# A change to a kernel

A Trainium2 kernel in raw Bass. Each change is traced through the code before it is run; then its result is given, and at the end why.

## The inputs

From the reference program:

~~~python
kernel_name = 'mk_seq_postln_d1_jaxref_r8_5bcde5'
_drawn_inputs = setup_inputs
def setup_inputs(seed: int=0):
    np.random.seed(seed)
    _w = jnp.asarray
    def _L0_attn_setup():
        import jax, jax.numpy as jnp
        import numpy as np
        HEADS = 64
        DIM_HEAD = 64
        SCALE = DIM_HEAD ** (-0.5)
        EPS = 1e-06
        key = jax.random.key(seed)
        ks = jax.random.split(key, 6)
        b, s, dim = (2, 512, 128)
        inner = HEADS * DIM_HEAD
        std = 0.02
        return {'x': jax.random.normal(ks[0], (b, s, dim), dtype=jnp.float32), 'Wq': jax.random.normal(ks[1], (dim, inner), dtype=jnp.float32) * std, 'Wk': jax.random.normal(ks[2], (dim, inner), dtype=jnp.float32) * std, 'Wv': jax.random.normal(ks[3], (dim, inner), dtype=jnp.float32) * std, 'Wo': jax.random.normal(ks[4], (inner, dim), dtype=jnp.float32) * std, 'bo': jnp.zeros((dim,), dtype=jnp.float32)}
    _L0_attn_in = _L0_attn_setup()
    def _L0_ffn_setup():
        import jax, jax.numpy as jnp
        import numpy as np
        BLOCK = 16
        _GRID = jnp.array([0.0, 0.5, 1.0, 1.5, 2.0, 3.0, 4.0, 6.0], dtype=jnp.float32)
        _MID = jnp.array([0.25, 0.75, 1.25, 1.75, 2.5, 3.5, 5.0], dtype=jnp.float32)
        def fp4_quant_dequant(x):
            shape = x.shape
            xb = x.reshape(shape[:-1] + (shape[-1] // BLOCK, BLOCK))
            scale = jnp.max(jnp.abs(xb), axis=-1, keepdims=True) / 6.0
            scale = jnp.maximum(scale, jnp.float32(1e-12))
            xn = xb / scale
            idx = jnp.searchsorted(_MID, jnp.abs(xn))
            q = _GRID[idx] * jnp.sign(xn) * scale
            return q.reshape(shape)
        def fp4_linear(x, w):
            xq = fp4_quant_dequant(x)
            wq = fp4_quant_dequant(w)
            return jnp.einsum('bsk,nk->bsn', xq, wq)
        key = jax.random.key(seed)
        k1, k2, k3, k4 = jax.random.split(key, 4)
        H, I = (128, 352)
        x = jax.random.normal(k1, (4, 512, H), dtype=jnp.float32)
        w_gate = jax.random.normal(k2, (I, H), dtype=jnp.float32) * 0.02
        w_up = jax.random.normal(k3, (I, H), dtype=jnp.float32) * 0.02
        w_down = jax.random.normal(k4, (H, I), dtype=jnp.float32) * 0.02
        return {'x': x, 'w_gate': w_gate, 'w_up': w_up, 'w_down': w_down}
    _L0_ffn_in = _L0_ffn_setup()
    _d = {'L0_attn_x': _L0_attn_in['x'], 'L0_attn_Wq': _L0_attn_in['Wq'], 'L0_attn_Wk': _L0_attn_in['Wk'], 'L0_attn_Wv': _L0_attn_in['Wv'], 'L0_attn_Wo': _L0_attn_in['Wo'], 'L0_attn_bo': _L0_attn_in['bo'], 'L0_ffn_w_gate': _L0_ffn_in['w_gate'], 'L0_ffn_w_up': _L0_ffn_in['w_up'], 'L0_ffn_w_down': _L0_ffn_in['w_down']}
    _x0 = _d['L0_attn_x']
    _d['L0_attn_x'] = jax.random.normal(jax.random.fold_in(jax.random.key(seed), 1), (32, 256, 128), dtype=_x0.dtype)
    del _x0
    return _d
def setup_inputs(seed=0):
    import zlib
    import numpy as np
    out = dict(_drawn_inputs(seed))
    spreads = {'L0_attn_bo': (0.0, 0.1)}
    factors = {'L0_attn_Wk': 5.071, 'L0_ffn_w_gate': 5.777, 'L0_ffn_w_up': 5.683, 'L0_ffn_w_down': 5.703}
    for name, (base, spread) in spreads.items():
        noise = np.random.default_rng([zlib.crc32(name.encode()), seed]).standard_normal(out[name].shape)
        drawn = base * np.exp(spread * noise) if base else spread * noise
        out[name] = jnp.asarray(drawn.astype(out[name].dtype))
    for name, factor in factors.items():
        out[name] = (out[name] * factor).astype(out[name].dtype)
    return out
~~~

## The kernel

This version passes the check below. Parts that the changes do not touch are left out, as marked.

~~~python
from contextlib import ExitStack
from dataclasses import dataclass
import concourse.bass as bass
from concourse import mybir
F32 = mybir.dt.float32
BF16 = mybir.dt.bfloat16
I32 = mybir.dt.int32
ALU = mybir.AluOpType
ACT = mybir.ActivationFunctionType
AX = mybir.AxisListType
P = 128
DIM = 128
HEADS = 64
DH = 64
HALF = DH // 2
T = 128
S = T // 2
VW = HALF + 1
PW = 2 * VW
VS = 36
FFN = 352
BLK = 16
EPS_NORM = 1e-6
EPS_LN = 1e-5
SCALE = DH ** -0.5
EC = 8
NC = HALF // EC
G = 8
NG = S // G
# ... lines 30 to 35 left out
NE = HALF // EB
NR = 4
# ... lines 38 to 40 left out
USES = ([("v", c) for c in range(NC)] + [("k", c) for c in range(NC)]
        + [u for c in range(NC) for u in (("q", c), ("out", 2 * c), ("out", 2 * c + 1))])
# ... lines 43 to 48 left out
class Turn:
# ... lines 50 to 54 left out
    def is_(self, n):
        return self.n == n
# ... lines 57 to 69 left out
    def attend(self): return self.live(1)
    @property
    def mid(self): return self.live(2)
# ... lines 73 to 75 left out
    def end(self): return self.live(4)
def attention_ffn(nc, x, wq, wk, wv, wo, bo, w_gate, w_up, w_down, out):
# ... lines 78 to 81 left out
    with ctx:
        def sb(name, shape, dt=F32):
            return ctx.enter_context(nc.sbuf_tensor(name, shape, dt))
        def sem(name):
            return ctx.enter_context(nc.semaphore(name))
        w_kvq = {k: sb(f"w_{k}", [P, 2, HALF * P], BF16) for k in "kvq"}
        w_o = sb("w_o", [P, 2, HALF * DIM], BF16)
        w_gu = sb("w_gu", [P, 2 * FFN])
        w_dn = sb("w_dn", [P, 3, DIM])
        k_acc = sb("k_acc", [P, EC * T])
        ks = sb("ks", [P, T])
        q32 = sb("q32", [P, QR, EC * T])
        q_nat = sb("q_nat", [P, 2 * 2 * HALF * S], BF16)
        q_bd = sb("q_bd", [P, 2 * 2 * DH * S], BF16)
        v_st = [sb(f"v_st{i}", [P, 2 * 2 * S * VS], BF16) for i in range(2)]
        o_st = [sb(f"o_st{i}", [P, 2 * 2 * S * HALF], BF16) for i in range(2)]
        swap = sb("swap", [P, 2 * S * VS], BF16)
        o32 = sb("o32", [P, OR, G * DH])
        nrm = sb("nrm", [P, NR, G])
        rec = sb("rec", [P, NR, G])
        xT = [sb(f"xT{i}", [P, 2, T], BF16) for i in range(2)]
        x_in = sb("x_in", [T, DIM])
        x_res = sb("x_res", [T, DIM])
        bo_b = sb("bo_b", [P, DIM])
# ... lines 106 to 112 stand in the diff
        sig, h = (sb(v, [T, FFN]) for v in ("sig", "h"))
        hsc = sb("hsc", [T, 2, FFN // BLK])
        hqT = sb("hqT", [P, 3, T])
        x1b = [sb(f"x1b{i}", [T, DIM]) for i in range(2)]
# ... lines 117 to 123 stand in the diff
        H = TB1[:, 0:FFN]
        Y = TB0[:, 0:DIM]
        def slot_cols(u):
            k = 2 * SLOT[u]
            return ps[:, k:k + 2, :].rearrange("p b (e t) -> p (b e) t", t=P)
        qbd = q_bd[:, :].rearrange("p (l k c m s) -> p l k c m s", l=2, k=NK, c=2, s=SB)
        qmat = q_bd[:, :].rearrange("p (l k m s) -> p l k m s", l=2, k=NK, s=SB)
        qnat = q_nat[:, :].rearrange("p (l a k e s) -> p l a k e s", l=2, a=2, k=NK, s=SB)
        vst = [v[:, :].rearrange("p (l b s e) -> p l b s e", l=2, b=2, s=S) for v in v_st]
        ost = [o[:, :].rearrange("p (l f b s e) -> p l f b s e", l=2, f=NE, b=2, e=EB) for o in o_st]
        omat = [o[:, :].rearrange("p (l f t e) -> p l f t e", l=2, f=NE, e=EB) for o in o_st]
        wmat = {k: w_kvq[k][:, :, :].rearrange("p l (e m) -> p l e m", m=P) for k in "kvq"}
        womat = w_o[:, :, :].rearrange("p l (e n) -> p l e n", n=DIM)
# ... lines 137 to 141 left out
        split_src = {k: stage[k].rearrange("p (h i d) -> p i h d", h=2, i=HALF) for k in "kvq"}
        s_wload = {k: sem(f"s_wload_{k}") for k in "kvqo"}
        s_whi = {k: sem(f"s_whi_{k}") for k in "kvqo"}
        s_wlo = {k: sem(f"s_wlo_{k}") for k in "kvqo"}
        s_fload, s_dload, s_const, s_consts, s_wstep, s_wquant, s_wT, s_ffnw, s_iota, s_clear = (
            sem(f"s_{v}") for v in "fload dload const consts wstep wquant wT ffnw iota clear".split())
        s_x = sem("s_x")
        s_xps = sem("s_xps")
        s_xhi, s_xlo = sem("s_xhi"), sem("s_xlo")
        s_done = {k: sem(f"s_done_{k}") for k in ("k", "v", "q", "out")}
        s_read = {k: sem(f"s_read_{k}") for k in ("k", "v", "q", "out")}
        s_kfirst = sem("s_kfirst")
        s_tree = sem("s_tree")
        s_ksps, s_ks = sem("s_ksps"), sem("s_ks")
        s_vhi, s_qhi, s_qlo = sem("s_vhi"), sem("s_qhi"), sem("s_qlo")
        s_vswap, s_qbd = sem("s_vswap"), sem("s_qbd")
        s_qstay, s_qstay_p = sem("s_qstay_act"), sem("s_qstay_pool")
        s_nrm, s_rec = sem("s_nrm"), sem("s_rec")
        s_ohi, s_olo, s_oswap = sem("s_ohi"), sem("s_olo"), sem("s_oswap")
        (s_xres, s_xb, s_y, s_r1, s_st1, s_agg1, s_ve1, s_rs1, s_x1, s_xmax, s_xsc, s_xrs, s_xn, s_xm, s_xk, s_xt, s_xs,
# ... lines 162 to 169 stand in the diff
            if u == ("k", 0):
                return s_kfirst, it + 1
            return s_read[kind], (it - 1 if kind == "out" else it) * PER[kind] + (c if kind == "k" else c + 1)
        def wait_slot(pe, it, u):
            i = USES.index(u)
            for back in range(1, 3 * len(USES)):
                j = i - back
                w, wit = USES[j % len(USES)], it + j // len(USES)
                if SLOT[w] != SLOT[u]:
# ... lines 179 to 191 left out
        def _(sp):
            gu = gu_raw.rearrange("p (g q k) -> p g q k", g=2, k=DIM)
            sp.dma_start(x_in[:, :], x_t[0:T, :]).then_inc(s_x, 16)
            for g, w in enumerate((w_gate, w_up)):
                sp.dma_start(gu[0:WP, g], w.rearrange("(q p) k -> p q k", p=WP)).then_inc(s_fload, 16)
            for k, w in (("v", wv), ("k", wk), ("q", wq)):
                sp.dma_start(stage[k], w).then_inc(s_wload[k], 16)
            for j in range(2):
                sp.dma_start(stage["o"][j * HEADS:(j + 1) * HEADS, :],
                             wo.rearrange("(i j e) n -> j i (e n)", j=2, e=HALF)[j]).then_inc(s_wload["o"], 16)
            sp.dma_start(dn_raw, w_down).then_inc(s_dload, 16)
            sp.dma_start(bo_b[:, :], bo.partition_broadcast(P)).then_inc(s_store, 16)
            sp.wait_ge(s_xps, 1)
            sp.dma_start(x_in[:, :], x_t[T:2 * T, :]).then_inc(s_x, 16)
            osw = swap[0:64, 0:2 * S * HALF].rearrange("p (l f r) -> p l f r", l=2, f=NE)
            vsw = swap[64:128, :].rearrange("p (l e) -> p l e", l=2)
            o4 = [o[:, :].rearrange("p (l f b r) -> p l b f r", l=2, f=NE, b=2) for o in o_st]
            v4 = [v[:, :].rearrange("p (l b e) -> p l b e", l=2, b=2) for v in v_st]
            def move(blocks4, stage_, done, count, step):
                dst, src = ((stage_, blocks4[64:128, :, 0]), (blocks4[64:128, :, 0], blocks4[0:64, :, 1]),
                            (blocks4[0:64, :, 1], stage_))[step]
                if count:
                    sp.wait_ge(done, count)
                sp.dma_start(dst, src).then_inc(done, 16)
            def q_move(l, par):
                e = (1 - par) * HALF
# ... lines 218 to 232 stand in the diff
                    sp.wait_ge(s_read["v"], chunks)
                    move(v4[t.par], vsw, s_vswap, vm[0], 0)
                if t.mid:
                    move(o4[t.par], osw, s_oswap, om[1], 1)
                if t.front:
                    move(v4[t.par], vsw, s_vswap, vm[1], 1)
                if t.mid:
                    move(o4[t.par], osw, s_oswap, om[2], 2)
                if t.live(-2):
                    sp.wait_ge(s_xps, t.n + 2)
                    sp.dma_start(x_in[:, :], x_t[bass.ts(t.n + 2, T), :]).then_inc(s_x, 16)
                if t.mid:
                    if t.back:
                        sp.wait_ge(s_r1, t.b + 1)
                    sp.dma_start(x_res[:, :], x_t[bass.ts(t.m, T), :]).then_inc(s_xres, 16)
                if t.front:
                    move(v4[t.par], vsw, s_vswap, vm[2], 2)
                if t.end:
                    sp.wait_ge(s_yo, t.e + 1)
                    sp.dma_start(out_t[bass.ts(t.e, T), :], y_out[:, :]).then_inc(s_store, 16)
                if t.front:
                    if t.attend:
                        sp.wait_ge(s_done["out"], ((t.o + 1) * NG))
                    else:
                        sp.wait_ge(s_clear, 2)
                    sp.wait_ge(s_qhi, ((t.n + 1) * NC))
                    q_move(0, 0)
                    q_move(0, 1)
            run_tiles(iteration)
            sp.wait_ge(s_store, 16 * (NT + 1))
        @block.tensor
        def _(pe):
# ... lines 265 to 268 left out
            gq = gu_q.rearrange("p (g k) -> p g k", k=DIM)
# ... lines 270 to 273 left out
            def transpose_down_weights():
                pe.wait_ge(s_wquant, 2)
                for c, (k0, kn) in enumerate(DOWN):
                    last = nc.tensor.transpose(TB1[0:kn, c * DIM:(c + 1) * DIM], dn_q[:, k0:k0 + kn], ident[:, :])
# ... lines 278 to 282 left out
            def project(t, kind, c):
                if not t.front:
                    return
                if c == 0:
                    if kind == "v":
                        pe.wait_ge(s_xlo, t.n + 1)
                    if t.is_(0):
                        pe.wait_ge(s_wlo[kind], 1)
                wait_slot(pe, t.n, (kind, c))
                dst = slot_cols((kind, c))
                for e in range(EC):
                    last = three(dst[:, e, :], lambda l: wmat[kind][:, l, c * EC + e, :], lambda l: xT[t.par][:, l, :])
                last.then_inc(s_done[kind], 1)
            def out_group(t, g):
                if not t.attend:
# ... lines 298 to 304 left out
                dst = slot_cols(("out", g))
# ... lines 306 to 309 left out
                last.then_inc(s_done["out"], 1)
            def wo_part(t, i):
                if not t.mid:
# ... lines 313 to 321 left out
                for j in range(j0, j1):
                    for k, (lo, lw) in enumerate(((0, 0), (0, 1), (1, 0))):
                        last = nc.tensor.matmul(Y, omat[t.par][:, lo, j // EB, :, j % EB], womat[:, lw, j, :],
                                                start=(j == 0 and k == 0), stop=(j == HALF - 1 and k == 2))
                if j1 == HALF:
                    last.then_inc(s_y, 1)
            def x_transpose(t):
# ... lines 329 to 333 left out
                elif t.attend:
                    pe.wait_ge(s_ks, t.n)
                nc.tensor.transpose(TB0[:, 0:T], x_in[:, :], ident[:, :]).then_inc(s_xps, 1)
            def h_transpose(t):
                if t.end:
                    pe.wait_ge(s_hq, t.e + 1)
# ... lines 340 to 342 left out
            def down(t):
                if t.end:
                    pe.wait_ge(s_hqT, t.e + 1)
                    for c, (k0, kn) in enumerate(DOWN):
                        last = nc.tensor.matmul(DN, hqT[0:kn, c, :], w_dn[0:kn, c, :],
                                                start=(c == 0), stop=(c == len(DOWN) - 1))
                    last.then_inc(s_dn, 1)
            def k_sum(t):
                if t.front:
                    pe.wait_ge(s_tree, (t.n + 1) * 3)
# ... lines 353 to 357 left out
            def xq_transpose(t):
                if t.back:
                    pe.wait_ge(s_xq, t.b + 1)
                    if t.end:
# ... lines 362 to 371 left out
            def iteration(t):
                project(t, "v", 0)
                project(t, "v", 1)
                if t.is_(0):
# ... lines 376 to 384 left out
                if t.is_(1):
# ... lines 386 to 409 left out
        def _(act):
            act.wait_ge(s_consts, 1)
            nc.scalar.activation(warm[:, :], consts[:, 1:2], ACT.Sigmoid)
            act.wait_ge(s_xps, 1)
            nc.scalar.copy(xT[0][:, 0, :], TB1[:, 0:T]).then_inc(s_xhi, 1)
            def weight_hi(k):
                act.wait_ge(s_wload[k], 16)
                nc.scalar.activation(wmat[k][:, 0].rearrange("p e (h m) -> p e h m", h=2), split_src[k], ACT.Copy,
                                     scale=SCALE if k == "q" else 1.0).then_inc(s_whi[k], 1)
            weight_hi("v")
            weight_hi("k")
# ... lines 421 to 427 stand in the diff
            def down_weights():
                act.wait_ge(s_wT, 2)
                for c, (k0, kn) in enumerate(DOWN):
                    last = nc.scalar.copy(w_dn[0:kn, c, :], TB1[0:kn, c * DIM:(c + 1) * DIM])
                last.then_inc(s_ffnw, 1)
            def v_hi(t, c):
                if not t.front:
                    return
                if c == 0 and t.is_(0):
                    act.wait_ge(s_clear, 1)
                if c == 0 and t.is_(1):
                    act.wait_ge(s_clear, 3)
                act.wait_ge(s_done["v"], t.n * NC + c + 1)
                dst = vst[t.par][:, 0].rearrange("p b s e -> p (b s) e")[:, :, c * EC:(c + 1) * EC]
                nc.scalar.copy(dst, slot_cols(("v", c)).rearrange("p e t -> p t e")).then_inc(s_vhi, 1)
# ... lines 443 to 446 left out
            def k_first(t):
                if t.front:
                    act.wait_ge(s_done["k"], t.n * NC + 1)
                    if t.attend:
                        act.wait_ge(s_ksps, t.n)
                    nc.scalar.activation(k_acc[:, :].rearrange("p (e t) -> p e t", t=T), slot_cols(("k", 0)),
                                         ACT.Relu).then_inc(s_kfirst, 1)
            def q_stay(t, l, a):
                if not t.attend:
                    return
                if t.is_(1):
                    act.wait_ge(s_clear, 2)
                else:
                    act.wait_ge(s_done["out"], t.o * NG)
                act.wait_ge(s_qlo if l else s_qhi, t.n * NC)
                rows, e = slice(a * 64, a * 64 + 64), a * HALF
                nc.scalar.copy(qbd[rows, l, :, a, e:e + HALF, :].rearrange("p k e s -> p k (e s)"),
                               qnat[rows, l, a].rearrange("p k e s -> p k (e s)")).then_inc(s_qstay, 1)
            def hq_copy(t):
                if t.end:
                    act.wait_ge(s_hps, t.e + 1)
                    for i, (k0, kn) in enumerate(DOWN):
                        last = nc.scalar.copy(hqT[0:kn, i, :], TB1[0:kn, i * T:(i + 1) * T])
# ... lines 470 to 474 left out
            def x1_keep(t):
                if t.back:
                    act.wait_ge(s_x1, t.b + 1)
                    nc.scalar.copy(x1b[1 - t.par][:, :], x1[:, :]).then_inc(s_x1b, 1)
# ... lines 479 to 482 left out
            def q_hi(t, c):
                if not t.front:
                    return
                if c == 0 and t.attend:
                    act.wait_ge(s_qbd, t.n * 64)
                act.wait_ge(s_read["q"], t.n * NC + c + 1)
                src = q32[:, c % QR, :].rearrange("p (e a k s) -> p a k e s", a=2, k=NK, s=SB)
                for a in range(2):
                    last = nc.scalar.copy(qnat[:, 0, a, :, c * EC:(c + 1) * EC, :], src[:, a])
                last.then_inc(s_qhi, 1)
            def sigmoid(t):
                if t.back:
                    if t.end:
# ... lines 496 to 506 stand in the diff
                if g == 0 and t.is_(2):
                    act.wait_ge(s_wlo["o"], 1)
                if g == 0 and t.back:
                    act.wait_ge(s_y, t.b + 1)
                act.wait_ge(s_read["out"], t.o * NG + g + 1)
                src = o32[:, g % OR, :].rearrange("p (s b f e) -> p b f s e", b=2, f=NE, e=EB)
                for a in range(2):
                    last = nc.scalar.copy(ost[1 - t.par][:, 0, :, a, g * G:(g + 1) * G, :], src[:, a])
                last.then_inc(s_ohi, 1)
            def iteration(t):
# ... lines 517 to 549 stand in the diff
            return a.rearrange("p (b k) -> p b k", k=BLK)
        def per_block(a, like):
            return a.unsqueeze(2).to_broadcast([like.shape[0], like.shape[1] // BLK, BLK])
        @block.vector
        def _(dve):
            nc.vector.memset(consts[:, 0:1], -0.5)
# ... lines 556 to 561 stand in the diff
                steps[0] += 1
                ins.then_inc(s_wstep, 1)
                dve.wait_ge(s_wstep, steps[0])
            dve.wait_ge(s_consts, 1)
            def quantise(raw, q, np_):
                nb, w = raw.shape[1] // BLK, raw.shape[1]
                raw, q, sc, rs = raw[0:np_], q[0:np_], w_sc[0:np_, 0:nb], w_sc[0:np_, 64:64 + nb]
                link(nc.vector.tensor_reduce(sc, blocks(raw), AX.X, ALU.max, apply_absolute_value=True))
                link(nc.vector.tensor_scalar(sc, sc, 1.0 / 6.0, 1e-12, ALU.mult, ALU.max))
                link(nc.vector.reciprocal(rs, sc))
                link(nc.vector.scalar_tensor_tensor(out=blocks(raw), in0=blocks(raw), scalar=BELOW_ONE,
                                                    in1=per_block(rs, raw), op0=ALU.mult, op1=ALU.mult))
                link(nc.vector.tensor_tensor(q.bitcast(I32), raw.bitcast(I32),
                                             consts[0:np_, 2:3].bitcast(I32).to_broadcast([np_, w]), ALU.bitwise_and))
                link(nc.vector.scalar_tensor_tensor(out=q, in0=q, scalar=MAGIC_STEP,
                                                    in1=consts[0:np_, 3:4].to_broadcast([np_, w]), op0=ALU.mult, op1=ALU.add))
                link(nc.vector.tensor_tensor(raw, q, raw, ALU.add))
                link(nc.vector.tensor_tensor(q, raw, q, ALU.subtract))
                nc.vector.tensor_tensor(blocks(q), blocks(q), per_block(sc, raw), ALU.mult).then_inc(s_wquant, 1)
            dve.wait_ge(s_fload, 32)
# ... lines 582 to 588 stand in the diff
                    if k == "q":
                        last = nc.vector.scalar_tensor_tensor(out=lo, in0=split_src["q"][:, :, hh], scalar=SCALE, in1=hi,
                                                              op0=ALU.mult, op1=ALU.subtract)
# ... lines 592 to 597 stand in the diff
                quantise(dn_raw, dn_q, P)
            def k_add(t, c):
                if not t.front:
                    return
                dve.wait_ge(s_done["k"], t.n * NC + c + 1)
                if c == 1:
                    dve.wait_ge(s_kfirst, t.n + 1)
                else:
                    dve.wait_ge(s_read["k"], t.n * PER["k"] + c - 1)
                acc = k_acc[:, :]
                nc.vector.scalar_tensor_tensor(out=acc, in0=slot_cols(("k", c)).rearrange("p e t -> p (e t)"), scalar=0.0,
                                               in1=acc, op0=ALU.max, op1=ALU.add).then_inc(s_read["k"], 1)
            def k_fold(t, i):
                if not t.front:
                    return
                if i:
                    dve.wait_ge(s_tree, t.n * 3 + i)
# ... lines 615 to 617 left out
                nc.vector.tensor_tensor(k_acc[:, 0:w], k_acc[:, 0:w], k_acc[:, w:2 * w], ALU.add).then_inc(s_tree, 1)
            def v_lo(t, c):
                if not t.front:
                    return
                dve.wait_ge(s_vhi, t.n * NC + c + 1)
                hi, lo = (vst[t.par][:, l].rearrange("p b s e -> p (b s) e")[:, :, c * EC:(c + 1) * EC] for l in range(2))
                nc.vector.tensor_tensor(lo, slot_cols(("v", c)).rearrange("p e t -> p t e"), hi,
                                        ALU.subtract).then_inc(s_read["v"], 1)
            def x_lo(t):
                if t.more:
                    dve.wait_ge(s_xhi, t.n + 2)
                    nc.vector.tensor_tensor(xT[1 - t.par][:, 1, :], TB0[:, 0:T], xT[1 - t.par][:, 0, :],
                                            ALU.subtract).then_inc(s_xlo, 1)
            def q_scale(t, c):
                if not t.front:
                    return
                if c == 0:
                    dve.wait_ge(s_ks, t.n + 1)
                dve.wait_ge(s_done["q"], t.n * NC + c + 1)
                if not (t.is_(0) and c < QR):
                    dve.wait_ge(s_qlo, t.n * NC + c + 1 - QR)
                nc.vector.scalar_tensor_tensor(
# ... lines 640 to 650 stand in the diff
                    r = slice(g % NR, g % NR + count)
                    nc.vector.reciprocal(rec[:, r, :], nrm[:, r, :]).then_inc(s_rec, count)
            def scale_o(t, g):
                if not t.attend:
                    return
                i = t.o * NG + g + 1
                dve.wait_ge(s_rec, i)
                if not (t.is_(1) and g < OR):
                    dve.wait_ge(s_olo, i - OR)
                nc.vector.tensor_tensor(
                    o32[:, g % OR, :].rearrange("p (s b e) -> p s b e", b=2, e=HALF),
                    slot_cols(("out", g))[:, :, 0:PW].rearrange("p s (b e) -> p s b e", b=2)[:, :, :, 0:HALF],
                    rec[:, g % NR, :].unsqueeze(2).unsqueeze(3).to_broadcast([P, G, 2, HALF]),
                    ALU.mult).then_inc(s_read["out"], 1)
            def top_bits(dst, src, out_sem):
                nc.vector.tensor_tensor(dst.bitcast(I32), src.bitcast(I32),
                                        consts[:, 2:3].bitcast(I32).to_broadcast([P, src.shape[1]]),
                                        ALU.bitwise_and).then_inc(out_sem, 1)
            def normalise(dst, src, sc, out_sem):
                nc.vector.scalar_tensor_tensor(out=blocks(dst), in0=blocks(src), scalar=BELOW_ONE,
                                               in1=per_block(sc, src), op0=ALU.mult, op1=ALU.mult).then_inc(out_sem, 1)
            def residual_1(t):
                if t.back:
                    dve.wait_ge(s_xb, t.b + 1)
                    dve.wait_ge(s_y, t.b + 1)
                    nc.vector.tensor_tensor(r1[:, :], Y, x_res[:, :], ALU.add).then_inc(s_r1, 1)
# ... lines 677 to 683 left out
            def mean_1(t):
                if t.back:
                    nc.vector.bn_aggr(mv1[:, :], st1[:, :]).then_inc(s_agg1, 1)
            def x_one(t):
                if t.back:
                    dve.wait_ge(s_rs1, t.b + 1)
                    nc.vector.scalar_tensor_tensor(out=x1[:, :], in0=r1[:, :], scalar=mv1[:, 0:1],
                                                   in1=rs1[:, 0:1].to_broadcast([T, DIM]), op0=ALU.subtract,
                                                   op1=ALU.mult).then_inc(s_x1, 1)
# ... lines 693 to 697 left out
            def x_scale(t):
                if t.back:
                    dve.wait_ge(s_xmax, t.b + 1)
                    nc.vector.tensor_scalar(xsc[:, 0, :], xsc[:, 1, :], 1.0 / 6.0, 1e-12, ALU.mult,
# ... lines 702 to 714 left out
            def x_step(t):
                if t.back:
                    dve.wait_ge(s_xm, t.b + 1)
                    nc.vector.scalar_tensor_tensor(out=xm[:, :], in0=xm[:, :], scalar=MAGIC_STEP,
                                                   in1=consts[:, 3:4].to_broadcast([T, DIM]), op0=ALU.mult,
                                                   op1=ALU.add).then_inc(s_xk, 1)
            def x_round(t):
                if t.back:
                    dve.wait_ge(s_xk, t.b + 1)
                    nc.vector.tensor_tensor(xq[:, :], xm[:, :], xq[:, :], ALU.add).then_inc(s_xt, 1)
            def x_grid(t):
                if t.back:
                    dve.wait_ge(s_xt, t.b + 1)
                    nc.vector.tensor_tensor(xq[:, :], xq[:, :], xm[:, :], ALU.subtract).then_inc(s_xs, 1)
            def residual_2(t):
                if t.end:
                    dve.wait_ge(s_dn, t.e + 1)
                    nc.vector.tensor_tensor(r2[:, :], DN, x1b[t.par][:, :], ALU.add).then_inc(s_r2, 1)
            def stats_2(t):
                if t.end:
                    dve.wait_ge(s_r2, t.e + 1)
                    nc.vector.bn_stats(st2[:, :], r2[:, :]).then_inc(s_st2, 1)
            def before_mean_2(t):
                if t.end:
                    dve.wait_ge(s_st2, t.e + 1)
# ... lines 740 to 752 stand in the diff
                    nc.vector.tensor_tensor(sig[:, :], TB0[:, 0:FFN], sig[:, :], ALU.mult).then_inc(s_gs, 1)
            def h_up(t):
                if t.back:
                    dve.wait_ge(s_gs, t.b + 1)
                    dve.wait_ge(s_up, t.b + 1)
                    nc.vector.tensor_tensor(H, H, sig[:, :], ALU.mult).then_inc(s_h, 1)
            def h_max(t):
                if t.back:
                    dve.wait_ge(s_h, t.b + 1)
                    nc.vector.tensor_reduce(hsc[:, 1, :], blocks(H), AX.X, ALU.max,
                                            apply_absolute_value=True).then_inc(s_hmax, 1)
            def h_scale(t):
                if t.back:
                    dve.wait_ge(s_hmax, t.b + 1)
                    nc.vector.tensor_scalar(hsc[:, 0, :], hsc[:, 1, :], 1.0 / 6.0, 1e-12, ALU.mult,
                                            ALU.max).then_inc(s_hsc, 1)
            def h_recip(t):
                if t.back:
                    dve.wait_ge(s_hsc, t.b + 1)
                    nc.vector.reciprocal(hsc[:, 1, :], hsc[:, 0, :]).then_inc(s_hrs, 1)
            def h_norm(t):
                if t.back:
                    dve.wait_ge(s_hrs, t.b + 1)
                    normalise(H, H, hsc[:, 1, :], s_hn)
# ... lines 777 to 780 left out
            def h_round(t):
                if t.back:
                    dve.wait_ge(s_hk, t.b + 1)
                    nc.vector.tensor_tensor(H, H, sig[:, :], ALU.add).then_inc(s_ht, 1)
            def h_grid(t):
                if t.back:
                    dve.wait_ge(s_ht, t.b + 1)
                    nc.vector.tensor_tensor(h[:, :], H, sig[:, :], ALU.subtract).then_inc(s_hs, 1)
            def iteration(t):
# ... lines 790 to 799 stand in the diff
                x_max(t)
                k_add(t, 2)
                x_lo(t)
                x_scale(t)
                k_add(t, 3)
                x_recip(t)
                x_norm(t)
                residual_2(t)
                x_top(t)
# ... lines 809 to 823 stand in the diff
                scale_o(t, 1)
                gate_sig(t)
# ... lines 826 to 833 stand in the diff
                scale_o(t, 3)
# ... lines 835 to 855 stand in the diff
        @block.gpsimd
        def _(pool):
            nc.gpsimd.memset(ident[:, :], 0.0)
            nc.gpsimd.memset(both[:, :], 0.0).then_inc(s_iota, 1)
            pool.wait_ge(s_iota, 1)
            pool.wait_ge(s_consts, 1)
            nc.gpsimd.affine_select(out=ident[:, :], in_=ident[:, :], compare_op=ALU.not_equal, fill=1.0, base=0,
                                    pattern=[[-1, P]], channel_multiplier=1)
            for i, base in enumerate((0, -DH, DH)):
                ins = nc.gpsimd.affine_select(out=both[:, :], in_=both[:, :], compare_op=ALU.not_equal, fill=1.0,
                                              base=base, pattern=[[-1, P]], channel_multiplier=1)
                if i < 2:
                    ins.then_inc(s_iota, 1)
                    pool.wait_ge(s_iota, 2 + i)
            ins.then_inc(s_const, 1)
            pool.wait_ge(s_wT, 1)
            nc.gpsimd.memset(vst[0][:, 0, :, :, HALF:VS], 1.0)
            nc.gpsimd.memset(vst[0][:, 1, :, :, HALF:VS], 0.0).then_inc(s_clear, 1)
            pool.wait_ge(s_wlo["k"], 1)
            nc.gpsimd.memset(q_bd[:, :].bitcast(F32), 0.0).then_inc(s_clear, 1)
# ... lines 876 to 881 stand in the diff
            def q_lo(t, c):
                if not t.front:
                    return
                pool.wait_ge(s_qhi, t.n * NC + c + 1)
                e = slice(c * EC, (c + 1) * EC)
                src = q32[:, c % QR, :].rearrange("p (e a k s) -> p a k e s", a=2, k=NK, s=SB)
                for a in range(2):
                    last = nc.gpsimd.tensor_tensor(qnat[:, 1, a, :, e, :], src[:, a], qnat[:, 0, a, :, e, :], ALU.subtract)
                last.then_inc(s_qlo, 1)
            def o_lo(t, g):
                if not t.attend:
                    return
                pool.wait_ge(s_ohi, t.o * NG + g + 1)
                src = o32[:, g % OR, :].rearrange("p (s b f e) -> p b f s e", b=2, f=NE, e=EB)
                hi, lo = (ost[1 - t.par][:, l, :, :, g * G:(g + 1) * G, :] for l in range(2))
                for a in range(2):
                    last = nc.gpsimd.tensor_tensor(lo[:, :, a], src[:, a], hi[:, :, a], ALU.subtract)
                last.then_inc(s_olo, 1)
            def rstd(tile, agg, mv, ve, rs, s_ve, s_rs):
                pool.wait_ge(agg, tile + 1)
                nc.gpsimd.tensor_tensor(ve[:, :], mv[:, 1:2], consts[:, 1:2], ALU.add).then_inc(s_ve, 1)
                pool.wait_ge(s_ve, tile + 1)
                nc.gpsimd.tensor_tensor(rs[:, :], ve[:, :], consts[:, 0:1], ALU.pow).then_inc(s_rs, 1)
            def rstd_1(t):
                if t.back:
                    rstd(t.b, s_agg1, mv1, ve1, rs1, s_ve1, s_rs1)
# ... lines 908 to 913 stand in the diff
                if t.is_(1):
                    pool.wait_ge(s_clear, 3)
# ... lines 916 to 924 stand in the diff
                                        ALU.mult).then_inc(s_qstay_p, 1)
                pool.wait_ge(s_qstay_p, t.n)
            def x_bias(t):
                if t.mid:
                    pool.wait_ge(s_xres, (t.m + 1) * 16)
                    nc.gpsimd.tensor_tensor(x_res[:, :], x_res[:, :], bo_b[:, :], ALU.add).then_inc(s_xb, 1)
            def x_back(t):
                if t.back:
                    pool.wait_ge(s_xs, t.b + 1)
# ... lines 934 to 945 stand in the diff
                q_lo(t, 0)
                o_lo(t, 0)
                o_lo(t, 1)
# ... lines 949 to 962 stand in the diff
def kernel(**inputs):
    import numpy as _np
    import concourse.bacc as _bacc
    from concourse import mybir as _mybir
    from concourse.bass_utils import run_bass_kernel_spmd as _run
    nc = _bacc.Bacc("TRN2", target_bir_lowering=False, num_devices=1,
                     dynamic_dma_scratch_size=1024)
    arrays, args = {}, []
# ... lines 971 to 979 left out
~~~

## The check

Each version is built for the chip and then run in the instruction-level simulator with its race detector on. The run must end, and the outputs must be finite and agree with the reference within bounds. A version can fail by a data race, a semaphore race, a deadlock, NaN or inf, wrong values, a read of memory that it has not written, or a refusal by the build. The simulator fills memory that was never written with NaN and refuses most reads of bytes that still belong to an earlier tile.

## Change 1, to the kernel above

~~~diff
--- before.py
+++ after.py
@@ -106,7 +106,7 @@
         ident = sb("ident", [P, P])
         both = sb("both", [P, P])
         warm = sb("warm", [P, 1])
-        consts = sb("consts", [P, 5])
+        consts = sb("consts", [P, 7])
         r1, x1, xm, xq = (sb(v, [T, DIM]) for v in ("r1", "x1", "xm", "xq"))
         xqT = sb("xqT", [P, T])
         xsc = sb("xsc", [T, 2, DIM // BLK])
@@ -117,7 +117,8 @@
         r2, y_out = (sb(v, [T, DIM]) for v in ("r2", "y_out"))
         st1, st2 = sb("st1", [T, 6]), sb("st2", [T, 6])
         mv1, mv2 = sb("mv1", [T, 2]), sb("mv2", [T, 2])
-        ve1, rs1, ve2, rs2 = (sb(v, [T, 1]) for v in ("ve1", "rs1", "ve2", "rs2"))
+        small = sb("small", [T, 6])
+        ve1, rs1, ve2, rs2, nm, nb = (small[:, i:i + 1] for i in range(6))
         ps = ctx.enter_context(nc.psum_tensor("ps", [P, 8, 512], F32))
         TB0, TB1 = ps[:, 2 * SLOTS, :], ps[:, 2 * SLOTS + 1, :]
         DN = TB1[:, 3 * T:3 * T + DIM]
@@ -162,8 +163,8 @@
          s_xq, s_xqps, s_xqT, s_gate, s_up, s_sig, s_gs, s_h) = (sem(f"s_{v}") for v in (
              "xres xb y r1 st1 agg1 ve1 rs1 x1 xmax xsc xrs xn xm xk xt xs xq xqps xqT gate up sig gs h").split())
         (s_hmax, s_hsc, s_hrs, s_hn, s_hm, s_hk, s_ht, s_hs, s_hq, s_hps, s_hqT, s_dn, s_x1b, s_r2, s_st2, s_agg2,
-         s_ve2, s_rs2, s_yo, s_store) = (sem(f"s_{v}") for v in (
-             "hmax hsc hrs hn hm hk ht hs hq hps hqT dn x1b r2 st2 agg2 ve2 rs2 yo store").split())
+         s_ve2, s_rs2, s_nm, s_nb, s_yo, s_store) = (sem(f"s_{v}") for v in (
+             "hmax hsc hrs hn hm hk ht hs hq hps hqT dn x1b r2 st2 agg2 ve2 rs2 nm nb yo store").split())
         PER = {"k": NC - 1, "v": NC, "q": NC, "out": NG}
         def slot_read(it, u):
             kind, c = u
@@ -218,15 +219,15 @@
                 sp.dma_start(qbd[par * 64:par * 64 + 64, l, :, par, e:e + HALF, :].rearrange("p k e s -> p k (e s)"),
                              qnat[e * 2:e * 2 + 64, l, par].rearrange("p k e s -> p k (e s)")).then_inc(s_qbd, 16)
             def iteration(t):
+                if t.attend:
+                    sp.wait_ge(s_qlo, (t.n * NC))
+                    q_move(1, 0)
+                    q_move(1, 1)
                 if t.mid:
                     groups, om = ((t.m + 1) * NG), [(t.m * 48 + 16 * i) for i in range(3)]
                     sp.wait_ge(s_ohi, groups)
                     sp.wait_ge(s_olo, groups)
                     move(o4[t.par], osw, s_oswap, om[0], 0)
-                if t.attend:
-                    sp.wait_ge(s_qlo, (t.n * NC))
-                    q_move(1, 0)
-                    q_move(1, 1)
                 if t.front:
                     vm, chunks = [(t.n * 48 + 16 * i) for i in range(3)], ((t.n + 1) * NC)
                     sp.wait_ge(s_vhi, chunks)
@@ -421,7 +422,6 @@
             act.wait_ge(s_wT, 1)
             nc.scalar.copy(w_gu[:, :].rearrange("p (g n) -> p g n", g=2),
                            ps[:, GU_BANK:GU_BANK + 2, 0:FFN]).then_inc(s_ffnw, 1)
-            weight_hi("q")
             def weight_o_hi():
                 act.wait_ge(s_wload["o"], 32)
                 nc.scalar.copy(w_o[:, 0, :], stage["o"]).then_inc(s_whi["o"], 1)
@@ -496,11 +496,25 @@
                         act.wait_ge(s_hs, t.e + 1)
                     act.wait_ge(s_gate, t.b + 1)
                     nc.scalar.activation(sig[:, :], TB0[:, 0:FFN], ACT.Sigmoid).then_inc(s_sig, 1)
+            def norm_o(t, g):
+                if not t.attend:
+                    return
+                if not (t.is_(1) and g < NR):
+                    act.wait_ge(s_rec, t.o * NG + g + 1 - NR)
+                act.wait_ge(s_done["out"], t.o * NG + g + 1)
+                nc.scalar.activation(nrm[:, g % NR, :], slot_cols(("out", g))[:, :, HALF], ACT.Identity,
+                                     bias=consts[:, 6:7]).then_inc(s_nrm, 1)
             def h_step(t):
                 if t.back:
                     act.wait_ge(s_hm, t.b + 1)
                     nc.scalar.activation(sig[:, :], sig[:, :], ACT.Identity, bias=consts[:, 3:4],
                                          scale=MAGIC_STEP).then_inc(s_hk, 1)
+            def y(t):
+                if t.end:
+                    act.wait_ge(s_store, 16 * (t.e + 1))
+                    act.wait_ge(s_nb, t.e + 1)
+                    nc.scalar.activation(y_out[:, :], r2[:, :], ACT.Identity, bias=nb[:, 0:1],
+                                         scale=rs2[:, 0:1]).then_inc(s_yo, 1)
             def o_hi(t, g):
                 if not t.attend:
                     return
@@ -517,33 +531,44 @@
                 v_hi(t, 0)
                 v_hi(t, 1)
                 v_hi(t, 2)
+                if t.is_(0):
+                    weight_hi("q")
                 v_hi(t, 3)
                 x_hi(t)
                 k_first(t)
                 if t.is_(0):
                     weight_o_hi()
                 q_stay(t, 1, 0)
+                q_stay(t, 0, 1)
                 hq_copy(t)
-                q_stay(t, 0, 1)
                 q_stay(t, 0, 0)
+                norm_o(t, 0)
                 k_sums(t)
                 if t.is_(1):
                     down_weights()
                 x1_keep(t)
+                norm_o(t, 1)
                 xq_copy(t)
                 q_hi(t, 0)
                 sigmoid(t)
                 o_hi(t, 0)
                 o_hi(t, 1)
+                norm_o(t, 2)
+                norm_o(t, 3)
+                y(t)
                 q_hi(t, 1)
                 o_hi(t, 2)
                 o_hi(t, 3)
+                norm_o(t, 4)
+                norm_o(t, 5)
                 q_hi(t, 2)
                 o_hi(t, 4)
+                h_step(t)
                 o_hi(t, 5)
+                norm_o(t, 6)
                 q_hi(t, 3)
+                norm_o(t, 7)
                 o_hi(t, 6)
-                h_step(t)
                 o_hi(t, 7)
             run_tiles(iteration)
         def blocks(a):
@@ -556,6 +581,8 @@
             nc.vector.memset(consts[:, 2:3], 4.0)
             nc.vector.memset(consts[:, 3:4], MAGIC)
             nc.vector.memset(consts[:, 4:5], 1.0)
+            nc.vector.memset(consts[:, 5:6], -1.0)
+            nc.vector.memset(consts[:, 6:7], EPS_NORM)
             nc.vector.memset(consts[:, 1:2], EPS_LN).then_inc(s_consts, 1)
             steps = [0]
             def link(ins):
@@ -582,7 +609,7 @@
             quantise(gu_raw, gu_q, WP)
             dve.wait_ge(s_xhi, 1)
             nc.vector.tensor_tensor(xT[0][:, 1, :], TB1[:, 0:T], xT[0][:, 0, :], ALU.subtract).then_inc(s_xlo, 1)
-            for k in "vkq":
+            def weight_lo(k):
                 dve.wait_ge(s_whi[k], 1)
                 for hh in range(2):
                     hi, lo = (wmat[k][:, l].rearrange("p e (h m) -> p e h m", h=2)[:, :, hh] for l in range(2))
@@ -592,6 +619,8 @@
                     else:
                         last = nc.vector.tensor_tensor(lo, split_src[k][:, :, hh], hi, ALU.subtract)
                 last.then_inc(s_wlo[k], 1)
+            weight_lo("v")
+            weight_lo("k")
             def down_quantise():
                 dve.wait_ge(s_dload, 16)
                 dve.wait_ge(s_wquant, 1)
@@ -640,11 +669,6 @@
                     out=q32[:, c % QR, :].rearrange("p (e t) -> p e t", t=T), in0=slot_cols(("q", c)), scalar=0.0,
                     in1=ks[:, :].unsqueeze(1).to_broadcast([P, EC, T]), op0=ALU.max, op1=ALU.mult
                 ).then_inc(s_read["q"], 1)
-            def norm_o(t, g):
-                if t.attend:
-                    dve.wait_ge(s_done["out"], t.o * NG + g + 1)
-                    nc.vector.tensor_scalar(nrm[:, g % NR, :], slot_cols(("out", g))[:, :, HALF], EPS_NORM, None,
-                                            ALU.add).then_inc(s_nrm, 1)
             def recip(t, g, count):
                 if t.attend:
                     dve.wait_ge(s_nrm, t.o * NG + g + count)
@@ -740,13 +764,6 @@
             def mean_2(t):
                 if t.end:
                     nc.vector.bn_aggr(mv2[:, :], st2[:, :]).then_inc(s_agg2, 1)
-            def y(t):
-                if t.end:
-                    dve.wait_ge(s_rs2, t.e + 1)
-                    dve.wait_ge(s_store, 16 * (t.e + 1))
-                    nc.vector.scalar_tensor_tensor(out=y_out[:, :], in0=r2[:, :], scalar=mv2[:, 0:1],
-                                                   in1=rs2[:, 0:1].to_broadcast([T, DIM]), op0=ALU.subtract,
-                                                   op1=ALU.mult).then_inc(s_yo, 1)
             def gate_sig(t):
                 if t.back:
                     dve.wait_ge(s_sig, t.b + 1)
@@ -790,10 +807,12 @@
                 residual_1(t)
                 stats_1(t)
                 before_mean_1(t)
+                mean_1(t)
                 v_lo(t, 0)
-                mean_1(t)
                 v_lo(t, 1)
                 v_lo(t, 2)
+                if t.is_(0):
+                    weight_lo("q")
                 x_one(t)
                 v_lo(t, 3)
                 k_add(t, 1)
@@ -809,15 +828,13 @@
                 k_fold(t, 0)
                 x_step(t)
                 k_fold(t, 1)
-                norm_o(t, 0)
+                x_round(t)
                 k_fold(t, 2)
-                x_round(t)
+                x_grid(t)
                 recip(t, 0, 1)
-                x_grid(t)
                 stats_2(t)
                 q_scale(t, 0)
                 before_mean_2(t)
-                norm_o(t, 1)
                 mean_2(t)
                 recip(t, 1, 1)
                 scale_o(t, 0)
@@ -826,8 +843,6 @@
                 h_up(t)
                 q_scale(t, 1)
                 h_max(t)
-                norm_o(t, 2)
-                norm_o(t, 3)
                 h_scale(t)
                 recip(t, 2, 2)
                 scale_o(t, 2)
@@ -835,21 +850,16 @@
                 h_recip(t)
                 q_scale(t, 2)
                 h_norm(t)
-                norm_o(t, 4)
-                norm_o(t, 5)
                 recip(t, 4, 2)
                 h_top(t)
                 scale_o(t, 4)
-                y(t)
-                norm_o(t, 6)
                 scale_o(t, 5)
                 q_scale(t, 3)
-                norm_o(t, 7)
+                h_round(t)
                 recip(t, 6, 2)
                 scale_o(t, 6)
+                h_grid(t)
                 scale_o(t, 7)
-                h_round(t)
-                h_grid(t)
                 if t.is_(0):
                     down_quantise()
             run_tiles(iteration)
@@ -876,6 +886,7 @@
             pool.wait_ge(s_wlo["q"], 1)
             nc.gpsimd.memset(vst[1][:, 0, :, :, HALF:VS], 1.0)
             nc.gpsimd.memset(vst[1][:, 1, :, :, HALF:VS], 0.0).then_inc(s_clear, 1)
+            pool.wait_ge(s_tree, 3)
             pool.wait_ge(s_whi["o"], 1)
             nc.gpsimd.tensor_tensor(w_o[:, 1, :], stage["o"], w_o[:, 0, :], ALU.subtract).then_inc(s_wlo["o"], 1)
             pool.wait_ge(s_store, 16)
@@ -908,6 +919,10 @@
             def rstd_2(t):
                 if t.end:
                     rstd(t.e, s_agg2, mv2, ve2, rs2, s_ve2, s_rs2)
+                    nc.gpsimd.tensor_tensor(nm[:, :], mv2[:, 0:1], consts[:, 5:6], ALU.mult).then_inc(s_nm, 1)
+                    pool.wait_ge(s_rs2, t.e + 1)
+                    pool.wait_ge(s_nm, t.e + 1)
+                    nc.gpsimd.tensor_tensor(nb[:, :], nm[:, :], rs2[:, :], ALU.mult).then_inc(s_nb, 1)
             def q_stay(t):
                 if not t.attend:
                     return
@@ -916,9 +931,12 @@
                 else:
                     pool.wait_ge(s_done["out"], t.o * NG)
                 pool.wait_ge(s_qlo, t.n * NC)
-                if t.back:
-                    pool.wait_ge(s_rs1, t.b + 1)
+                if t.mid:
+                    pool.wait_ge(s_olo, t.o * NG)
+                if t.back:
                     pool.wait_ge(s_x1, t.b + 1)
+                if t.end:
+                    pool.wait_ge(s_hq, t.e + 1)
                 held = qnat[64:128, 1, 1].rearrange("p k e s -> p k (e s)")
                 nc.gpsimd.tensor_tensor(qbd[64:128, 1, :, 1, HALF:DH, :].rearrange("p k e s -> p k (e s)"),
                                         held, consts[64:128, 4:5].unsqueeze(2).to_broadcast([64, NK, HALF * SB]),
@@ -934,12 +952,13 @@
                     nc.gpsimd.tensor_tensor(blocks(xq[:, :]), blocks(xq[:, :]), per_block(xsc[:, 0, :], xq[:, :]),
                                             ALU.mult).then_inc(s_xq, 1)
             def h_back(t):
-                if t.back:
-                    pool.wait_ge(s_hs, t.b + 1)
+                if t.end:
+                    pool.wait_ge(s_hs, t.e + 1)
                     nc.gpsimd.tensor_tensor(blocks(h[:, :]), blocks(h[:, :]), per_block(hsc[:, 0, :], h[:, :]),
                                             ALU.mult).then_inc(s_hq, 1)
             def iteration(t):
                 rstd_1(t)
+                h_back(t)
                 q_stay(t)
                 x_back(t)
                 rstd_2(t)
@@ -949,14 +968,13 @@
                 q_lo(t, 1)
                 o_lo(t, 2)
                 o_lo(t, 3)
+                x_bias(t)
                 q_lo(t, 2)
                 o_lo(t, 4)
                 o_lo(t, 5)
-                x_bias(t)
+                q_lo(t, 3)
                 o_lo(t, 6)
-                h_back(t)
                 o_lo(t, 7)
-                q_lo(t, 3)
             run_tiles(iteration)
 _INS = ['L0_attn_x', 'L0_attn_Wq', 'L0_attn_Wk', 'L0_attn_Wv', 'L0_attn_Wo', 'L0_attn_bo', 'L0_ffn_w_gate',
         'L0_ffn_w_up', 'L0_ffn_w_down']
~~~

### Trace

1. Hunks in order.
- `consts` grows from 5 to 7 columns. `ve1, rs1, ve2, rs2` become columns of `small`, which adds `nm` and `nb`.
- Semaphores `s_nm` and `s_nb` are added.
- SP: `q_move(1, *)` goes ahead of the first `o4` move.
- ACT: `weight_hi("q")` moves into turn 0. `norm_o` and `y` arrive from DVE. One `q_stay` moves ahead of `hq_copy`, and `h_step` ahead of `o_hi(t, 5)`.
- DVE: two memsets are added and `weight_lo` is split, with "q" inside turn 0. `norm_o` and `y` leave. `mean_1`, `x_round`, `x_grid`, `h_round` and `h_grid` move earlier.
- Pool: `s_tree` wait before `w_o`; `nm`/`nb` ops in `rstd_2`; `q_stay` waits changed; `h_back` one turn later; `x_bias` and `q_lo(t, 3)` earlier.

2. Constants. Both new memsets precede `memset(consts[:, 1:2], EPS_LN).then_inc(s_consts, 1)`. ACT and Pool each wait `s_consts, 1` before use, and the VectorE queue is strict FIFO by the Trainium skill's PSUM page, so columns 5 and 6 are written under those names first. The bias and scale of the new activations are [P,1] operands, which ScalarE takes. The added space is a few bytes. `small` columns are disjoint 4-byte words.

3. Turns: `o=n-1`, `m=n-2`, `b=n-3`, `e=n-4`, from the `live` arguments and the counts. SP `q_move(1, *)` at n=1 waits `s_qlo >= NC`. It overwrites `q_bd` half l=1. Can PE still be reading it? At turn n-1, SP ended with `sp.wait_ge(s_done["out"], ((t.o + 1) * NG))`, which is all groups issued in turn n-1; at turn 0 it was `s_clear, 2`. That closes it. `s_qbd` goes 32 (turn 0), 64 (top of turn 1), then 96 only after `s_qhi` reaches 2·NC. ACT waits 64 at n=1 before `q_hi(t, 0)`, so no other increment can meet that wait.

4. `norm_o` on ACT. It waits `s_done["out"]` and writes `nrm[g % 4]`. At o=0, g=4 it waits `s_rec >= 1`, g=7 waits 4. At o=1, g=0 waits 5 and `s_rec` stands at 8 after the previous turn. DVE steps are 1,2,4,6,8, so every `nrm` row is read before reuse. DVE `recip` waits `s_nrm` to g+count and only ACT increments it. Bank clash on the out slot? DVE `scale_o(g)` waits `s_rec`, which follows `s_nrm`, which follows the ACT read. PE reuses the slot after `s_read["out"]`. Ordered on both sides.

5. Cycles among ACT, DVE and Pool in a middle turn. `recip(0,1)` needs `norm_o(0)`, which ACT places after `hq_copy` and the stays. `hq_copy` needs `s_hps`, then `s_hq` from Pool `h_back`, which needs the previous turn's `s_hs` and sits behind `rstd_1`. `rstd_1` needs `mean_1`, now ahead of `v_lo(t, 0)` and right behind `before_mean_1`. No return edge.
`recip(1,1)` needs `norm_o(1)`, after `k_sums` (needs `k_fold(t, 2)`, earlier on DVE).
`recip(2,2)` needs `norm_o(2)` and `norm_o(3)`, behind `q_hi(t,0)`, `sigmoid` and `o_hi(0..1)`; `q_scale(0)` and `scale_o(0..1)` all precede it.
`recip(4,2)` needs `y`, `q_hi(1)` and `o_hi(2..3)` first: `scale_o(3)` and `q_scale(1)` precede it, and `y` needs `s_nb`, whose `s_agg2` comes from `mean_2` before `recip(1,1)`.
`h_round` needs `h_step`, behind `q_hi(2)` and `o_hi(4)`: `q_scale(2)` and `scale_o(4)` precede it.
`recip(6,2)` needs `o_hi(5)`, `norm_o(6)`, `q_hi(3)` and `norm_o(7)`: `scale_o(5)` and `q_scale(3)` precede it. The DVE-ACT chain closes.

6. Could PE hold `out_group(t, 1)` behind a gate matmul that needs `xq_copy`, which ACT now issues after `norm_o(t, 1)`? That would be a cycle. The PE body after its first lines is left out. `USES` puts out 0 and out 1 directly after q 0, but does not place the gate matmul. Not settled by printed lines.

7. Pool order: `q_stay` waits `s_x1` (DVE `x_one`, which needs only `rstd_1`, already issued) and its own `s_olo`, `s_hq`. The dropped `s_rs1` wait is implied by `s_x1`, since `x_one` waits `s_rs1`. `x_bias` waits `s_xres`; SP reaches that DMA after `s_xps >= n+2` and the first two v moves, both early in the turn (`x_lo` needs the same transpose). `q_lo(t, 3)` before `o_lo(t, 6)` matches ACT, where `q_hi(t, 3)` precedes `o_hi(t, 6)`.

8. `y` on ACT against the next writer of `r2`. `residual_2` at n+1 waits `s_dn`, from `down`, which waits `s_hqT`, posted by ACT `hq_copy` at n+1. The PSUM page gives ScalarE a strict FIFO queue, so `y` of turn n is earlier. The same chain protects `nb` and `rs2`, since Pool rewrites them only after `s_agg2` of n+1. `y_out` is guarded by `s_store >= 16*(e+1)`: `bo_b` plus e stores.

9. `mv2` is read by Pool for `nm`; the removed DVE `y` took its `s_rs2` wait away. DVE `mean_2` of n+1 follows `residual_2`, hence `s_dn`, `s_hps`, `s_hq` of n+1. Pool issued `h_back` of n+1 after `rstd_2` of n, and ACT `y`, in that same chain, waited `s_nb`, whose op waited `s_nm >= e+1`. So the read has completed. The GPSIMD warning about cores is met by explicit `s_rs2` and `s_nm` waits. Numerically, r2·rs2 + (−mean·rs2) equals the old form.

10. `h_back` one turn late: `h` and `hsc[:, 0]` stay live. `h_scale` and `h_grid` of n+1 come after `residual_2` of n+1, which follows `s_hq`. `sig` is protected by `s_hs, t.e + 1` in `sigmoid`. The count over all tiles is unchanged.

11. "q" weights in turn 0. The `stage` aliases are left out. The old Pool memset of `q_bd` waited only `s_wlo["k"]`, with DVE still to read `stage["q"]`, and `vst[1]` waited `s_wlo["q"]`. That points at `vst[1]` for the alias, first used at turn 1 behind `s_clear, 3`. `v_hi` on `vst[0]` could overlap the DVE read before too. DVE's `weight_lo("q")` precedes its `k_add` and `q_scale`, and PE waits `s_wlo[kind]` before q. ACT `weight_hi("q")` needs only the load; DVE reaches it after `v_lo(2)`, which needs `v_hi(2)`, issued before it. No cycle.

12. Pool's `s_tree >= 3` in turn 0 comes from three `k_fold` increments, whose chain needs from Pool only `s_const` and `s_clear` 1, both posted earlier.

13. Nothing printed fails. The riskiest new access is ACT's read of `r2` and `nb` in `y`, closed by `pe.wait_ge(s_hqT, t.e + 1)` in `down`. The remaining doubts are the unseen PE order (step 6, a hang) and the stage aliases (step 11, a race). The forecast is a pass.

Verdict before the run: it passes the check (chance of passing: 82 in 100).

### Result

The version passed the check. It also gave the right result on a Trainium2 chip.

## Why change 1 passed

A near version failed with a data race:

~~~text
RaceCondition: Serialization hazard (Pool instruction with Q7 core 4 reading SBUF partitions 64-79 then Pool instruction with Q7 core 0 reading SBUF partitions 64-79): the earlier instruction is Pool instruction #50 and engine Pool is only synchronized with Pool instructions through #46 when the current instruction issues; two Q7 cores both reading, or both writing, the same 16 SBUF partitions at the same time can corrupt data and hang the Pool engine (seen on trn2 hardware). Make the Pool engine wait for the earlier instruction's completion before it issues the current one.
Earlier instruction:
[cut]
~~~

From that version to this one:

~~~diff
--- before.py
+++ after.py
@@ -932,4 +932,6 @@
                     pool.wait_ge(s_done["out"], t.o * NG)
                 pool.wait_ge(s_qlo, t.n * NC)
+                if t.mid:
+                    pool.wait_ge(s_olo, t.o * NG)
                 if t.back:
                     pool.wait_ge(s_x1, t.b + 1)
~~~

The place most likely to break is Pool's `q_stay`. Its operands are `qnat[64:128, ...]` and `qbd[64:128, ...]`, so, with Q7 cores counted from the start partition, core 0 reads partitions 64-79. Pool instructions that start at partition 0 serve those partitions with core 4. The rule comes from the message: two cores must not both read, or both write, the same 16 partitions at once. The GPSIMD page adds that consecutive Pool instructions are no barrier between cores.

The change makes `o_lo(t, 7)` the last Pool work of a turn, after `q_lo(t, 3)`. The wait `s_qlo, t.n * NC` therefore no longer covers the tail. Before the change, `q_lo(t, 3)` came last and that wait covered it.

`if t.mid: pool.wait_ge(s_olo, t.o * NG)` closes this. At n=2 it waits for 8, all of turn 1's groups. At n=1 no `o_lo` has run, and `s_qlo` suffices. `s_x1` follows `rstd_1`, and `s_hq` covers the moved `h_back`.

The near version lacks only that wait. Its message says #50 is outstanding and Pool is synchronized through #46. Four instructions fit `o_lo(t, 6)` and `o_lo(t, 7)` at two each, so the pair is likely turn 1's last `o_lo` and turn 2's `q_stay`.

The trace in hindsight. The forecast was right, but the real risk was not examined. The deciding place was step 7, which lists "its own `s_olo`, `s_hq`" and says nothing of what `s_olo` prevents.

Step 9's "The GPSIMD warning about cores is met by explicit `s_rs2` and `s_nm` waits" is not wrong, since both waits are there, but it looks at a place where the warning does not arise. Those operands all start at partition 0, so each core reads what it wrote itself. The cores differ at `q_stay`, which starts at 64, and `s_olo`, `s_x1` and `s_hq` order it. Step 13 accordingly named `y` as riskiest, while the near run failed on Pool.

Step 6 rested on left-out PE lines and step 11 on left-out `stage` aliases. The pass settles that no hang and no reported race arises from either in this version.

To carry over. When Pool work is reordered ahead of a Pool instruction whose operands start at a partition other than 0, check that its waits cover the completion of whichever Pool instructions now come last before it, because different Q7 cores then touch the same partitions.
